# A change to a kernel

A Trainium2 kernel in raw Bass. Each change is traced through the code before it is run; then its result is given, and at the end why.

## The inputs

The reference program's inputs, by name, type and shape:

~~~text
L0_attn_x: float32 [1, 2048, 128]
L0_attn_W_in_o: float32 [128, 512]
L0_attn_b_in_o: float32 [512]
L0_attn_W_out_o: float32 [256, 128]
L0_attn_b_out_o: float32 [128]
L0_attn_W_in_i: float32 [256, 512]
L0_attn_conv_w: float32 [256, 4]
L0_attn_conv_b: float32 [256]
L0_attn_W_xp: float32 [256, 160]
L0_attn_W_dt: float32 [128, 256]
L0_attn_b_dt: float32 [256]
L0_attn_A_log: float32 [256, 16]
L0_attn_D_skip: float32 [256]
L0_attn_W_out_i: float32 [256, 256]
L0_ffn_ln1_w: float32 [128]
L0_ffn_ln1_b: float32 [128]
L0_ffn_q_w: float32 [128, 128]
L0_ffn_q_b: float32 [128]
L0_ffn_k_w: float32 [128, 128]
L0_ffn_k_b: float32 [128]
L0_ffn_v_w: float32 [128, 128]
L0_ffn_v_b: float32 [128]
L0_ffn_o_w: float32 [128, 128]
L0_ffn_o_b: float32 [128]
L0_ffn_ln2_w: float32 [128]
L0_ffn_ln2_b: float32 [128]
L0_ffn_router_w: float32 [128, 16]
L0_ffn_fc1_w: float32 [16, 128, 512]
L0_ffn_fc1_b: float32 [16, 512]
L0_ffn_fc2_w: float32 [16, 512, 128]
L0_ffn_fc2_b: float32 [16, 128]
L1_attn_Wq: float32 [128, 128]
L1_attn_Wk: float32 [128, 128]
L1_attn_Wv: float32 [128, 128]
L1_attn_Wo: float32 [128, 128]
L1_ffn_router_w: float32 [8, 128]
L1_ffn_experts_bias: float32 [8]
L1_ffn_w1: float32 [8, 128, 256]
L1_ffn_w3: float32 [8, 128, 256]
L1_ffn_w2: float32 [8, 256, 128]
L1_ffn_sw1: float32 [1, 128, 256]
L1_ffn_sw3: float32 [1, 128, 256]
L1_ffn_sw2: float32 [1, 256, 128]
~~~

## The kernel

This version passes the check below. Parts that the changes do not touch are left out, as marked.

~~~python
from contextlib import ExitStack
import concourse.bass as bass
from concourse import mybir
ALU = mybir.AluOpType
ACT = mybir.ActivationFunctionType
AX = mybir.AxisListType
F32 = mybir.dt.float32
BF16 = mybir.dt.bfloat16
I32 = mybir.dt.int32
P = 128
T = 2048
D = 128
NT = T // P
CW = 512
NC = T // CW
DI = 256
NM = DI // P
NS = 16
HALF = T // 2
EPS = 1e-5
NEG = -3.0e38
NH = 16
HD = D // NH
SCORE_SCALE = HD ** -0.5
ROWS = 9 * HD
E0, F0, CAP = 16, 512, 2 * (T // 16)
E1, F1 = 8, 256
SLOTS = E0 * CAP
def ds(i, n):
    return bass.ds(i * n, n)
def program(nc, a, out):
    with ExitStack() as ctx:
        ctx.enter_context(nc.allow_non_contiguous_dma(reason="small per-channel vectors"))
        def sb(name, shape, dt=F32):
            return ctx.enter_context(nc.sbuf_tensor(name, shape, dt))
        def sem(name):
            return ctx.enter_context(nc.semaphore(name))
        arena = sb("arena", [P, 18, T])
        extra = sb("extra", [P, 4112])
        psum_a = ctx.enter_context(nc.psum_tensor("psum_a", [P, T], F32))
        psum_b = ctx.enter_context(nc.psum_tensor("psum_b", [P, T], F32))
        psum_ab = [psum_a, psum_b]
        def slot(i):
            return arena[:, i, :]
        def pair(i):
            return arena[:, i:i + 2, :]
        def tiled(ap):
            return ap.rearrange("p (t d) -> p t d", d=D)
        ident = sb("ident", [P, P])
        ident_bf = sb("ident_bf", [P, P], BF16)
# ... lines 51 to 53 left out
        mask_q = sb("mask_q", [P, P], BF16)
# ... lines 55 to 81 left out
        NCONST = 9
# ... lines 83 to 85 left out
        NORMS = ["ln_a", "ln_b", "ln_b1", "ln_b2", "ln_c", "ln_d"]
        tile_stats, tile_aggr, var_ready, std_ready, rstd_ready, tile_normed = (
            sem(n) for n in ("tile_stats", "tile_aggr", "var_ready", "std_ready", "rstd_ready", "tile_normed"))
        def normed(name):
            return NC * (NORMS.index(name) + 1)
        def turn_normed(e, name, xn, filled):
            for c in range(NC):
                e.wait_ge(tile_normed, normed(name) - NC + c + 1)
                for t in range(4 * c, 4 * c + 4):
                    i = e.transpose(psum_a[:, t * P:(t + 1) * P], xn[:, t * P:(t + 1) * P], ident[:, :])
                i.then_inc(filled, 1)
        def read_turned(e, xT, filled, read):
            for c in range(NC):
                e.wait_ge(filled, c + 1)
                e.activation(xT[:, c * CW:(c + 1) * CW], psum_a[:, c * CW:(c + 1) * CW], ACT.Copy).then_inc(read, 1)
        counts = {"dve": 0, "act": 0, "pool": 0}
        def dve_link(e, ins):
            counts["dve"] += 1
            ins.then_inc(dve_step, 1)
            e.wait_ge(dve_step, counts["dve"])
        def act_link(e, ins):
            counts["act"] += 1
            ins.then_inc(act_step, 1)
            e.wait_ge(act_step, counts["act"])
        def pool_link(e, ins):
            counts["pool"] += 1
            ins.then_inc(pool_step, 1)
            e.wait_ge(pool_step, counts["pool"])
# ... lines 114 to 138 left out
        def norm_act(e, name):
            e.wait_ge(var_ready, NORMS.index(name) + 1)
            e.activation(spread[:, :], spread[:, :], ACT.Sqrt).then_inc(std_ready, 1)
# ... lines 142 to 201 left out
        MAMBA_LOADS = 13
        def row_of(v):
            return v.rearrange("(a n) -> a n", a=1).to_broadcast([P, v.shape[0]])
# ... lines 205 to 229 left out
        CONSTS = 12
        def mamba_pool(e):
# ... lines 232 to 235 left out
            e.tensor_tensor(tiled(x_tok), tiled(x_tok), b_out_row.unsqueeze(1).to_broadcast([P, NT, D]), ALU.add).then_inc(x_scaled, 1)
            def state(step, first=False):
                e.wait_ge(c_copied, step + 1)
                e.wait_ge(scan_done, 2 * step + 1)
                if not first:
                    e.wait_ge(y_added, 2 * step - 1)
                e.tensor_tensor(hc[:, 0, :], hs[:, 0, :], c_copy, ALU.mult).then_inc(hc0_done, 1)
# ... lines 243 to 245 left out
        def mamba_pe(e):
            e.wait_ge(consts_ready, CONSTS)
            e.wait_ge(mamba_weights_loaded, 16 * MAMBA_LOADS)
            def piece(n, emit, free=None):
                if n >= 2:
                    e.wait_ge(piece_freed, n - 1)
                emit(psum_ab[n % 2]).then_inc(piece_filled, 1)
            def transposes(ps):
                for t in range(NT):
                    i = e.transpose(ps[:, t * P:(t + 1) * P], xn[:, t * P:(t + 1) * P], ident[:, :])
                return i
            def product(lhs, rhs, m=P):
                def emit(ps):
                    for c in range(NC):
                        for k in range(len(lhs)):
                            i = e.matmul(ps[0:m, c * CW:(c + 1) * CW], lhs[k], rhs[k][:, c * CW:(c + 1) * CW],
                                         start=(k == 0), stop=(k == len(lhs) - 1))
                    return i
                return emit
# ... lines 265 to 280 left out
            for h in range(2):
                if h:
                    e.wait_ge(yg_ready, h)
                cols = slice(h * HALF, (h + 1) * HALF)
                def spread_row(r, dst, done):
                    for c in range(2):
                        i = e.matmul(dst[:, c * CW:(c + 1) * CW], select[:, bass.ds(r, 1), :].rearrange("p a b -> p (a b)"),
                                     bc_parts[:, h * HALF + c * CW:h * HALF + (c + 1) * CW], start=True, stop=True)
                    i.then_inc(done, 1)
                def add_y(m, step, start, stop):
                    e.wait_ge((hc0_done, hc1_done)[m], step + 1)
                    for c in range(2):
                        i = e.matmul(psum_b[:, m * HALF + c * CW:m * HALF + (c + 1) * CW], ident[:, :],
                                     hc[:, m, c * CW:(c + 1) * CW], start=start, stop=stop, skip_group_check=True)
                    i.then_inc(y_added, 1)
# ... lines 296 to 301 left out
                spread_row(NS, psum_a[:, HALF:T], c_spread)
                def state(n, first=False, ahead=True):
                    step = h * NS + n
                    e.wait_ge(hc1_done, step + 1)
                    e.wait_ge(c_copied, step + 1)
                    spread_row(NS + n + 1, psum_a[:, HALF:T], c_spread)
                    if ahead:
                        e.wait_ge(dBu_done, step + 2)
                        spread_row(n + 2, psum_a[:, 0:HALF], b_spread)
                    for m in range(NM):
                        add_y(m, step, first, False)
# ... lines 313 to 318 left out
                for m in range(NM):
                    add_y(m, h * NS + NS - 1, False, True)
            def out_tokens(ps):
                for t in range(NT):
                    for k in range(NM):
                        i = e.matmul(ps[:, t * P:(t + 1) * P], out_i[:, k, t * P:(t + 1) * P], w_out_o[:, k, :],
                                     start=(k == 0), stop=(k == NM - 1))
                return i
# ... lines 327 to 331 left out
        def mamba_act(e):
# ... lines 333 to 335 left out
            def read(n, dst, func, bias=None, m=P):
                e.wait_ge(piece_filled, n + 1)
                if bias is None:
                    e.activation(dst, psum_ab[n % 2][0:m, :], func).then_inc(piece_freed, 1)
                else:
                    e.activation(dst, psum_ab[n % 2][0:m, :], func, bias=bias).then_inc(piece_freed, 1)
# ... lines 342 to 366 left out
            e.wait_ge(a_ready, 1)
            def decay(h, n, b, first=False):
                if not first:
                    e.wait_ge(scan_done, 2 * (h * NS + n) - 2)
                for m in range(NM):
                    e.activation(dA[b][:, m, :], delta[:, m, h * HALF:(h + 1) * HALF], ACT.Exp,
                                 scale=a_neg[:, m, bass.ds(n, 1)]).then_inc(dA_ready, 1)
            def copy_c(step, first=False):
                e.wait_ge(c_spread, step + 1)
                if not first:
                    e.wait_ge(hc0_done, step)
                e.activation(c_copy, psum_a[:, HALF:T], ACT.Copy).then_inc(c_copied, 1)
# ... lines 379 to 388 left out
        def mamba_dve(e):
# ... lines 390 to 423 left out
            for h in range(2):
                cols = slice(h * HALF, (h + 1) * HALF)
                def weighted_input(n, b):
                    e.wait_ge(b_spread, h * NS + n + 1)
                    e.tensor_tensor(dBu[b], du[:, :, cols], psum_a[:, 0:HALF].unsqueeze(1).to_broadcast([P, NM, HALF]),
                                    ALU.mult).then_inc(dBu_done, 1)
                def state(n, b, first=False, last=False):
                    step = h * NS + n
                    e.wait_ge(dBu_done, step + 1)
                    if not first:
                        e.wait_ge(hc0_done, step)
                        e.wait_ge(hc1_done, step)
                    for m in range(NM):
                        e.wait_ge(dA_ready, 2 * step + m + 1)
                        start = 0.0 if h == 0 else carry[:, m, bass.ds(n, 1)]
                        e.tensor_tensor_scan(hs[:, m, :], dA[b][:, m, :], dBu[b][:, m, :], start, ALU.mult, ALU.add).then_inc(scan_done, 1)
                    if not last:
                        weighted_input(n + 1, 1 - b)
                    e.wait_ge(scan_done, 2 * step + 2)
                    if h == 0:
                        e.tensor_copy(carry[:, :, bass.ds(n, 1)], hs[:, :, HALF - 1:HALF])
                    e.wait_ge(c_copied, step + 1)
                    if not first:
                        e.wait_ge(y_added, 2 * step)
                    e.tensor_tensor(hc[:, 1, :], hs[:, 1, :], psum_a[:, HALF:T], ALU.mult).then_inc(hc1_done, 1)
# ... lines 449 to 466 left out
            e.wait_ge(piece_filled, 16)
            e.wait_ge(x_scaled, 1)
            e.tensor_tensor(x1, psum_ab[15 % 2][:, :], x_tok, ALU.add).then_inc(x1_ready, 1)
            e.wait_ge(x1_ready, 1)
        QT = NT
        GROUPS = []
        for c in range(NC):
            for j in range(0, 4 * c, 2):
                GROUPS.append((c, [(j, CW, 0, 0), (j + 1, CW, CW, 0)]))
            if c == 0:
                GROUPS += [(0, [(0, CW, 0, P), (1, CW, CW, 2 * P)]), (0, [(2, CW, 0, 3 * P), (3, CW, CW, 4 * P)])]
            else:
                GROUPS += [(c, [(4 * c, 4 * P, 0, P), (4 * c + 1, 3 * P, CW, P)]),
                           (c, [(4 * c + 2, 2 * P, 0, P), (4 * c + 3, P, 2 * P, P)])]
        NG = len(GROUPS)
        NP = NG // 2
        LAST = [max(g for g in range(NG) if GROUPS[g][0] == c) for c in range(NC)]
        FIRST = [min(g for g in range(NG) if GROUPS[g][0] == c) for c in range(NC)]
        MAX_PIECES = [(i, c) for i in range(QT) for c in range(i // 4 + 1)]
        NB = 3
        AHEAD_MAX = 16
        def step_order(turns, maxima=True, early=True, scores=True):
            order = []
            queue = [("max", n, 1) for n in range(AHEAD_MAX, len(MAX_PIECES))] if maxima else []
            found = len(queue)
            queue += [("max", n, 2) for n in range(AHEAD_MAX)] if early else []
            if maxima:
                queue.insert(min(found + 3, len(queue)), ("maxrow", 0, 1))
            for t in range(NG):
                g = t + 2
                if g < NG or scores:
                    order.append(("scores", g % NG, g // NG))
                share = 2 if t < NG - 2 else 1 if t == NG - 2 else 0
                order += queue[0:share]
                del queue[0:share]
                if t % 2:
                    order.append(("context", t // 2, 0))
                    for c in range(NC - 1):
                        if turns and t // 2 == LAST[c] // 2 + 1:
                            order.append(("turn", c, 0))
            return order + queue + ([("turn", NC - 1, 0)] if turns else [])
        def ring_of(order):
            return [x for x in order if x[0] in ("max", "maxrow", "turn", "skip")]
        ORDERS = [step_order(turns=False), step_order(turns=True)]
        ORDERS[1] += [("skip", 0, 0)] * (-(len(ring_of(ORDERS[0])) + len(ring_of(ORDERS[1]))) % NB)
        RINGS = [ring_of(order) for order in ORDERS]
        PAIR = sum(len(ring) for ring in RINGS)
        PAIRS = NH // 2
        LAST_ORDERS = [step_order(turns=False, early=False), step_order(turns=True, maxima=False, early=False, scores=False)]
        LAST_RINGS = [ring_of(order) for order in LAST_ORDERS]
        FIRST_RING = ([("max", n, 1) for n in range(len(MAX_PIECES))] + [("max", n, 2) for n in range(3)] + [("maxrow", 0, 1)]
                      + [("max", n, 2) for n in range(3, AHEAD_MAX)])
        AHEAD = NB + -len(FIRST_RING) % NB
        START = AHEAD + len(FIRST_RING)
        def is_last(pair):
            return isinstance(pair, int) and pair == PAIRS - 1
        def order_of(pair, b):
            return (LAST_ORDERS if is_last(pair) else ORDERS)[b]
        def rings_of(pair):
            return LAST_RINGS if is_last(pair) else RINGS
        def first_piece(pair, b):
            return START + pair * PAIR + b * len(rings_of(pair)[0])
        def phase(pair, b):
            return (START + b * len(rings_of(pair)[0])) % NB
        def turned(pair, c):
            return first_piece(pair, 1) + rings_of(pair)[1].index(("turn", c, 0)) + 1
        class Attention:
            pass
        def attention(L, x_in, norm, w_cols, wt_raw):
# ... lines 536 to 541 left out
            s.parts_stored = sem(f"att{L}_parts_stored")
            s.ring_filled = sem(f"att{L}_ring_filled")
            s.ring_freed = sem(f"att{L}_ring_freed")
            s.scores_filled = sem(f"att{L}_scores_filled")
            s.exp_done = sem(f"att{L}_exp_done")
# ... lines 547 to 564 left out
            s.q_dram = nc.dram_tensor(f"q_parts{L}", [NH, 3, HD, T], BF16).ap()
            s.k_dram = nc.dram_tensor(f"k_parts{L}", [NH, 5, HD, T], BF16).ap()
            s.m_dram = nc.dram_tensor(f"max_rows{L}", [2, 3 * QT, P], BF16).ap()
# ... lines 568 to 588 left out
        def ring(n):
            return psum_b[:, (n % NB) * CW:(n % NB + 1) * CW]
        context_bank = psum_b[:, NB * CW:(NB + 1) * CW]
        def ones_column(b):
            return b * (HD + 1) + HD
        def att_sync(e, s):
# ... lines 595 to 602 left out
            e.wait_ge(s.ones_set, 1)
            def load(q, k, h, b, done):
                for r in range(3):
                    e.dma_start(q[24 * r:24 * r + 24, b, :],
                                s.q_dram[bass.ds(h, 1), :, :, :].rearrange("a i d t -> (a i d) t")).then_inc(done, 16)
                    e.dma_start(k[24 * r:24 * r + 24, b, :],
                                s.k_dram[bass.ds(h, 1), r:r + 3, :, :].rearrange("a i d t -> (a i d) t")).then_inc(done, 16)
            def maxrow(h, b):
                e.wait_ge(s.maxrow_turned, h + 1)
                e.dma_start(s.m_dram[b, :, :], s.mrow[:, b, :]).then_inc(s.maxrow_stored, 16)
                e.wait_ge(s.maxrow_stored, 16 * (h + 1))
                e.dma_start(s.eq[ROWS:ROWS + 3, b, :], s.m_dram[b, :, :].rearrange("(i t) p -> i (t p)", i=3)).then_inc(s.maxrow_loaded[b], 16)
            def step(h, b, load_max=True):
                e.wait_ge(s.context_done, NP * h + 2)
                load(s.eq, s.ek, h + 1, 1 - b, s.e_loaded[1 - b])
                maxrow(h + 1, 1 - b)
                if load_max:
                    load(s.mq, s.mk, h + 3, 1 - b, s.m_loaded[1 - b])
            load(s.mq, s.mk, 0, 0, s.m_loaded[0])
            load(s.mq, s.mk, 1, 1, s.m_loaded[1])
            load(s.eq, s.ek, 0, 0, s.e_loaded[0])
            maxrow(0, 0)
            load(s.mq, s.mk, 2, 0, s.m_loaded[0])
            with e.Fori(0, NH // 2 - 2) as i:
                step(2 * i, 0)
# ... lines 628 to 630 left out
        def att_pool(e, s):
            e.wait_ge(s.xT_read, NC)
            e.memset(s.ek[64:ROWS + 3, :, :], 1.0).then_inc(s.ones_set, 1)
            e.wait_ge(s.ones_set, 1)
            e.memset(s.vs[:, :, :, :], 0.0).then_inc(s.staging_set, 1)
# ... lines 636 to 639 left out
            def stage(h, b):
                e.tensor_copy(s.vs[:, b, :, ones_column(b) - HD:ones_column(b)], tiled(s.v)[:, :, bass.ds(h * HD, HD)]).then_inc(s.value_staged, 1)
            def later(h, b):
                e.wait_ge(s.context_done, NP * (h - 1) + 2)
                stage(h, b)
# ... lines 645 to 649 left out
        def att_pe(e, s):
            if s.wt_raw is not None:
                e.wait_ge(tile_normed, normed(s.norm) - NC + 1)
                for i in range(4):
# ... lines 654 to 657 left out
            for n in range(2):
                for c in range(NC):
                    if n == 0:
                        e.wait_ge(s.xT_read, c + 1)
                    i = e.matmul(psum_ab[1 - n][:, c * CW:(c + 1) * CW], s.w[:, n, :], s.xT[:, c * CW:(c + 1) * CW], start=True, stop=True)
                i.then_inc(s.qkv_filled, 1)
            e.wait_ge(s.qkv_read, 1)
            for t in range(NT):
                i = e.matmul(psum_b[:, t * P:(t + 1) * P], s.xT[:, t * P:(t + 1) * P], s.w[:, 2, :], start=True, stop=True)
            i.then_inc(s.qkv_filled, 1)
            e.wait_ge(s.qkv_read, 3)
            e.sem_inc(s.ring_filled, AHEAD)
            e.sem_inc(s.context_done, 2)
            def ring_wait(at):
                e.wait_ge(s.ring_freed, at - NB + 1)
            def ring_piece(h, b, n, x):
                ps, kind, k = ring(n), x[0], x[1]
                if kind == "max":
                    i, c = MAX_PIECES[k]
                    width = min(CW, (i + 1) * P - c * CW)
                    diagonal = c == i // 4
                    m = e.matmul(ps[:, 0:width], s.mq[0:ROWS, b, i * P:(i + 1) * P], s.mk[0:ROWS, b, c * CW:c * CW + width],
                                 start=True, stop=not diagonal)
                    if diagonal:
                        m = e.matmul(ps[:, width - P:width], ident_bf[:, :], mask_q[:, :], start=False, stop=True)
                else:
                    e.wait_ge(s.maxrow_split, h + 1)
                    m = e.transpose(ps[:, 0:64].bitcast(BF16), s.mparts[:, :], ident_bf[:, :])
                m.then_inc(s.ring_filled, 1)
            def scores_group(h, b, g):
                c, blocks = GROUPS[g]
                e.wait_ge(s.exp_done, NG * h + g + 1)
                for j, width, at, masked in blocks:
                    ps = psum_a[:, (g % 2) * HALF + at:(g % 2) * HALF + at + width]
                    m = e.matmul(ps, s.ek[0:ROWS + 3, b, j * P:(j + 1) * P], s.eq[0:ROWS + 3, b, (c + 1) * CW - width:(c + 1) * CW],
                                 start=True, stop=not masked)
                    if masked:
                        m = e.matmul(ps[:, 0:masked], ident_bf[:, :], mask_k[:, CW - masked:CW], start=False, stop=True)
                m.then_inc(s.scores_filled, 1)
            def context(h, b, p):
                c = GROUPS[2 * p][0]
                e.wait_ge(s.exp_done, NG * h + 2 * p + 4)
                if 2 * p == FIRST[c]:
                    e.wait_ge(s.context_read, NC * h + c + 1)
                for g in (2 * p, 2 * p + 1):
                    for j, width, at, masked in GROUPS[g][1]:
                        k = j % 4
                        m = e.matmul(context_bank[32 * k:32 * k + 32, CW - width:CW], s.vs[:, b, j, :], s.pt[:, g % 4, at:at + width],
                                     start=(j < 4), stop=(j >= 4 * c), skip_group_check=True)
                m.then_inc(s.context_done, 1)
            def turn(pair, c, n):
                e.wait_ge(s.context_read, NC * (2 * pair + 1) + c + 2)
                for t in range(4):
                    m = e.matmul(ring(n)[:, 32 * t:32 * t + 2 * (HD + 1)], s.oe[:, c, t * P:(t + 1) * P], sum_groups[:, :],
                                 start=True, stop=True)
                m.then_inc(s.ring_filled, 1)
            def step(pair, b):
                h, idx = 2 * pair + b, 0
                for kind, k, ahead in order_of(pair, b):
                    if kind == "scores":
                        if ahead and k == 0:
                            e.wait_ge(s.e_loaded[1 - b], 96 * (pair + b + 1))
                            e.wait_ge(s.maxrow_loaded[1 - b], 16 * (pair + b + 1))
                        scores_group(h + ahead, (b + ahead) % 2, k)
                    elif kind == "context":
                        if k == 0:
                            e.wait_ge(s.value_staged, h + 1)
                        context(h, b, k)
                    else:
                        if kind == "max" and ahead == 2 and k == 0:
                            e.wait_ge(s.m_loaded[b], 96 * (pair + 2))
                        ring_wait(first_piece(pair, b) + idx)
                        if kind == "skip":
                            e.wait_ge(s.ring_filled, first_piece(pair, b) + idx)
                            e.sem_inc(s.ring_filled, 1)
                        elif kind == "turn":
                            turn(pair, k, phase(pair, b) + idx)
                        else:
                            ring_piece(h + ahead, (b + ahead) % 2, phase(pair, b) + idx, (kind, k))
                        idx += 1
            e.wait_ge(s.m_loaded[0], 96)
            for n, (kind, k, ahead) in enumerate(FIRST_RING):
                if (kind, k, ahead) == ("max", 0, 2):
                    e.wait_ge(s.m_loaded[1], 96)
                ring_wait(AHEAD + n)
                ring_piece(ahead - 1, ahead - 1, AHEAD + n, (kind, k))
            e.wait_ge(s.e_loaded[0], 96)
            e.wait_ge(s.maxrow_loaded[0], 16)
            scores_group(0, 0, 0)
            scores_group(0, 0, 1)
            with e.Fori(0, PAIRS - 1) as i:
                step(i, 0)
                step(i, 1)
            step(PAIRS - 1, 0)
            step(PAIRS - 1, 1)
            e.wait_ge(s.ring_freed, turned(PAIRS - 1, NC - 1))
            for t in range(NT):
                i = e.transpose(psum_a[:, t * P:(t + 1) * P], s.ctx[:, t * P:(t + 1) * P], ident[:, :])
# ... lines 756 to 760 left out
        def att_act(e, s):
            if s.wt_raw is not None:
                e.wait_ge(s.weights_turned, 1)
                e.activation(s.w[:, :, :].rearrange("p a n -> p (a n)"), psum_b[:, 0:4 * P], ACT.Copy).then_inc(s.weights_read, 1)
            read_turned(e, s.xT, s.xT_filled, s.xT_read)
            for n, (scale, bias) in enumerate(((SCORE_SCALE, q_b_scaled), (1.0, k_b))):
                e.wait_ge(s.qkv_filled, n + 1)
                if s.L == 0:
                    e.activation(s.full[n], psum_ab[1 - n][:, :], ACT.Identity, scale=scale, bias=bias).then_inc(s.qkv_read, 1)
                else:
                    e.activation(s.full[n], psum_ab[1 - n][:, :], ACT.Copy, scale=scale).then_inc(s.qkv_read, 1)
            if s.L == 1:
                e.wait_ge(s.qkv_filled, 3)
                e.activation(s.v, psum_b[:, :], ACT.Copy).then_inc(s.qkv_read, 1)
            e.wait_ge(s.qkv_read, 3)
            e.sem_inc(s.exp_done, 2)
            e.sem_inc(s.context_read, 1)
            def read_context(pair, c):
                e.wait_ge(s.context_done, NP * (2 * pair) + LAST[c] // 2 + 3)
                e.wait_ge(s.ring_filled, turned(pair - 1, c))
                e.activation(s.oe[:, c, :], context_bank, ACT.Copy).then_inc(s.context_read, 1)
            def exp_group(h, g):
                width = sum(w for _, w, _, _ in GROUPS[g][1])
                e.wait_ge(s.scores_filled, NG * h + g + 1)
                e.wait_ge(s.context_done, NP * h + g // 2 + 1)
                e.activation(s.pt[:, g % 4, 0:width], psum_a[:, (g % 2) * HALF:(g % 2) * HALF + width], ACT.Exp).then_inc(s.exp_done, 1)
            def step(pair, b, last=False):
                for g in range(2, NG + 2):
                    if g < NG or not last:
                        exp_group(2 * pair + b + g // NG, g % NG)
                    if b == 0 and g - 2 in LAST:
                        read_context(pair, LAST.index(g - 2))
            exp_group(0, 0)
            exp_group(0, 1)
# ... lines 795 to 801 left out
        def att_dve(e, s, finish):
# ... lines 803 to 805 left out
                dve_link(e, e.tensor_tensor(s.rest, s.full[n], parts[:, 0, :], ALU.subtract))
                dve_link(e, e.tensor_copy(parts[:, 1, :], s.rest))
                e.tensor_tensor(parts[:, 2, :], s.rest, parts[:, 1, :], ALU.subtract).then_inc(s.qk_split, 1)
                e.wait_ge(s.qk_split, n + 1)
            if s.L == 0:
                e.wait_ge(s.qkv_filled, 3)
                e.tensor_tensor(tiled(s.v), tiled(psum_b[:, :]), v_b_row.unsqueeze(1).to_broadcast([P, NT, D]), ALU.add).then_inc(s.qkv_read, 1)
            e.wait_ge(s.qkv_read, 3)
            dve_link(e, e.memset(s.mpart, NEG))
            dve_link(e, e.memset(s.mparts, 0.0))
            e.sem_inc(s.ring_freed, AHEAD)
            def link(h, k, ins):
                ins.then_inc(s.split_step, 1)
                e.wait_ge(s.split_step, 4 * h + k + 1)
            def ring_read(pair, b, ps, number, x):
                h = 2 * pair + b + x[2]
                e.wait_ge(s.ring_filled, number + 1)
                if x[0] == "max":
                    i, c = MAX_PIECES[x[1]]
                    width = min(CW, (i + 1) * P - c * CW)
                    e.tensor_reduce(s.mpart[:, i, c:c + 1], ps[:, 0:width], AX.X, ALU.max).then_inc(s.ring_freed, 1)
                    if x[1] == len(MAX_PIECES) - 1:
                        e.wait_ge(s.ring_freed, number + 1)
                        link(h, 0, e.tensor_reduce(s.mneg, s.mpart, AX.X, ALU.max, negate=True))
                        link(h, 1, e.tensor_copy(s.mparts[:, 0:16], s.mneg))
                        link(h, 2, e.tensor_tensor(s.mrest, s.mneg, s.mparts[:, 0:16], ALU.subtract))
                        link(h, 3, e.tensor_copy(s.mparts[:, 16:32], s.mrest))
                        e.tensor_tensor(s.mparts[:, 32:48], s.mrest, s.mparts[:, 16:32], ALU.subtract).then_inc(s.maxrow_split, 1)
                elif x[0] == "maxrow":
                    e.tensor_copy(s.mrow[:, (b + 1) % 2, :], ps[0:48, 0:64].bitcast(BF16)).then_inc(s.maxrow_turned, 1)
                    e.wait_ge(s.maxrow_turned, h + 1)
                    e.sem_inc(s.ring_freed, 1)
                elif x[0] == "skip":
                    e.wait_ge(s.ring_freed, number)
                    e.sem_inc(s.ring_freed, 1)
                else:
                    c = x[1]
                    got = ps[:, 0:P].rearrange("p (t k) -> p t k", k=32)[:, :, 0:2 * (HD + 1)].rearrange("p t (g j) -> p t g j", g=2)
                    e.reciprocal(s.recip[:, c % 2, :, :], got[:, :, :, HD]).then_inc(s.recip_ready, 1)
                    e.wait_ge(s.recip_ready, NC * pair + c + 1)
                    e.tensor_tensor(tiled(s.ctx)[:, 4 * c:4 * c + 4, bass.ds(2 * pair * HD, 2 * HD)].rearrange("p t (g j) -> p t g j", g=2),
                                    got[:, :, :, 0:HD], s.recip[:, c % 2, :, :].unsqueeze(3).to_broadcast([P, 4, 2, HD]),
                                    ALU.mult).then_inc(s.ring_freed, 1)
            def add_context(pair, c):
                e.wait_ge(s.context_done, NP * (2 * pair + 1) + LAST[c] // 2 + 3)
                e.tensor_tensor(s.oe[:, c, :], s.oe[:, c, :], context_bank, ALU.add).then_inc(s.context_read, 1)
            def step(pair, b):
                idx = 0
                for x in order_of(pair, b):
                    if x[0] == "context" and b == 1 and 2 * x[1] + 1 in LAST:
                        add_context(pair, LAST.index(2 * x[1] + 1))
                    elif x[0] in ("max", "maxrow", "turn", "skip"):
                        ring_read(pair, b, ring(phase(pair, b) + idx), first_piece(pair, b) + idx, x)
                        idx += 1
            for n, x in enumerate(FIRST_RING):
                ring_read(-1, 1, ring(AHEAD + n), AHEAD + n, x)
            with e.Fori(0, PAIRS - 1) as i:
                step(i, 0)
                step(i, 1)
            step(PAIRS - 1, 0)
            step(PAIRS - 1, 1)
            e.wait_ge(s.out_filled, 1)
            finish(e, s)
        hidden = slot(0)
        hidden2 = slot(2)
        att0 = attention(0, slot(2), "ln_b1", w_att[0], None)
        h_biased = sem("h_biased")
        ln1_scaled = sem("ln1_scaled")
        hidden2_ready = sem("hidden2_ready")
        ATT_LOADS = 16
        def attention_loads(e):
            names = ("q", "k", "v", "o")
            for i, n in enumerate(names):
                e.dma_start(w_att[0][:, i, :], a[f"L0_ffn_{n}_w"]).then_inc(attention_weights_loaded, 16)
                e.dma_start(w_raw[:, i, :], a[f"L1_attn_W{n}"]).then_inc(attention_weights_loaded, 16)
            for dst, src in ((q_b, "q_b"), (k_b, "k_b")):
                e.dma_start(dst, a[f"L0_ffn_{src}"].rearrange("(p a) -> p a", a=1)).then_inc(attention_weights_loaded, 16)
            for dst, src in ((ln1_w, "ln1_w"), (ln1_b, "ln1_b"), (v_b_row, "v_b"), (o_b_row, "o_b"), (ln2_w, "ln2_w"), (ln2_b, "ln2_b")):
                e.dma_start(dst, row_of(a[f"L0_ffn_{src}"])).then_inc(attention_weights_loaded, 16)
        def wide(row):
            return row.unsqueeze(1).to_broadcast([P, NT, D])
        def att0_before_dve(e):
            norm_dve(e, "ln_b", x1, hidden)
            e.wait_ge(attention_weights_loaded, 16 * ATT_LOADS)
            e.tensor_scalar(q_b_scaled, q_b, SCORE_SCALE, None, ALU.mult)
            norm_dve(e, "ln_b1", hidden, att0.xn, affine=(ln1_w, ln1_b))
        def att0_before_pool(e):
            e.wait_ge(attention_weights_loaded, 16 * ATT_LOADS)
            e.wait_ge(tile_normed, normed("ln_b1"))
            e.tensor_tensor(tiled(hidden), tiled(hidden), wide(o_b_row), ALU.add).then_inc(h_biased, 1)
            e.wait_ge(h_biased, 1)
        def att0_finish(e, s):
            e.wait_ge(h_biased, 1)
            e.tensor_tensor(hidden2, psum_b[:, :], hidden, ALU.add).then_inc(hidden2_ready, 1)
            e.wait_ge(hidden2_ready, 1)
        def top_two(e, link, logits, picks, E, expert_ids, largest, second, spare, spare2, index):
            def wide_e(v):
                return v.unsqueeze(2).to_broadcast([P, NT, E])
            source = logits
            for k, value in enumerate((largest, second)):
                link(e, e.tensor_reduce(value, source, AX.X, ALU.max))
                link(e, e.tensor_tensor(spare, source, wide_e(value), ALU.is_equal))
                link(e, e.scalar_tensor_tensor(spare, spare, -64.0, expert_ids, ALU.mult, ALU.add))
                link(e, e.tensor_reduce(index, spare, AX.X, ALU.min))
                link(e, e.tensor_scalar(index, index, 64.0, None, ALU.add))
                link(e, e.tensor_tensor(picks[k], expert_ids, wide_e(index), ALU.is_equal))
# ... lines 912 to 917 left out
        KF = F0 // P
        ST = CAP // P
# ... lines 920 to 928 left out
        small = arena[:, 12:14, :].rearrange("p a n -> p (a n)")
        def cut(at, n):
            return small[:, at:at + n]
        def by_expert(v, E=E0):
            return v.rearrange("p (t e) -> p t e", e=E)
# ... lines 934 to 937 left out
        before = cut(2560, 512).rearrange("p (t s e) -> p t s e", s=2, e=E0)
        largest, second, index, total, = (cut(3072 + 16 * i, 16) for i in range(4))
# ... lines 940 to 944 left out
        DUMP = SLOTS
        xin_dram = nc.dram_tensor("expert_inputs", [SLOTS + 2 * T, D], F32).ap()
        eout_dram = nc.dram_tensor("expert_outputs", [SLOTS + P, D], F32).ap()
# ... lines 948 to 962 left out
        def moe0_zero(e):
            e.wait_ge(zeros_set, 1)
            rows_each = 1024 // D
            for i in range(SLOTS // (P * rows_each)):
                e.dma_start(xin_dram[i * P * rows_each:(i + 1) * P * rows_each, :].rearrange("(p r) d -> p (r d)", p=P),
                            zeros[:, :]).then_inc(dram_zeroed, 16)
            e.dma_start(eout_dram[SLOTS:SLOTS + P, :], zeros[:, 0:D]).then_inc(dram_zeroed, 16)
        ZEROED = 16 * (SLOTS // (P * 8) + 1)
# ... lines 971 to 975 left out
            def weights(x, b):
                e.dma_start(fc1[:, b, :], a["L0_ffn_fc1_w"][bass.ds(x, 1), :, :].rearrange("a d f -> (a d) f")).then_inc(fc_loaded[b], 16)
                e.dma_start(fc2[:, b, :, :], a["L0_ffn_fc2_w"][bass.ds(x, 1), :, :].rearrange("a (k p) n -> p (a k) n", p=P)).then_inc(fc_loaded[b], 16)
            def inputs(x, b):
                e.dma_start(x_exp[:, b, :, :], xin_dram[bass.ds(x * CAP, CAP), :].rearrange("(s p) d -> p s d", p=P)).then_inc(x_exp_loaded[b], 16)
            def store(x, b):
                e.wait_ge(y_exp_ready, x + 1)
                e.dma_start(eout_dram[bass.ds(x * CAP, CAP), :].rearrange("(s p) d -> p s d", p=P), y_exp[:, b, :, :]).then_inc(y_exp_stored[b], 16)
# ... lines 984 to 988 left out
            def follow(x, b, more=True):
                if more:
                    e.wait_ge(x_exp_read, x + 1)
                    inputs(x + 2, b)
                store(x, b)
                if more:
                    weights(x + 2, b)
# ... lines 996 to 1018 left out
        def moe0_pe(e):
# ... lines 1020 to 1030 left out
            e.wait_ge(routed, 1)
            def up(x, pair, b, first=False):
                ps = psum_ab[b]
                e.wait_ge(x_exp_loaded[b], 16 * (pair + 1))
                for s in range(ST):
                    i = e.transpose(ps[:, s * P:(s + 1) * P], x_exp[:, b, s, :], ident[:, :])
                i.then_inc(x_exp_turned, 1)
                e.wait_ge(fc_loaded[b], 32 * (pair + 1))
                e.wait_ge(x_exp_read, x + 1)
                for k in range(KF):
                    i = e.matmul(ps[:, CW + k * CAP:CW + (k + 1) * CAP], fc1[:, b, k * P:(k + 1) * P], x_expT[:, b, :], start=True, stop=True)
                i.then_inc(h_filled, 1)
            def down(x, b):
                ps = psum_ab[b]
                e.wait_ge(h_ready, x + 1)
                for s in range(ST):
                    o = ps[:, 3 * CW + s * P:3 * CW + (s + 1) * P]
                    e.matmul(o, ones_row[:, :], fc2_b[:, ds(x, D)], start=True, stop=False)
                    for k in range(KF):
                        i = e.matmul(o, h_exp[:, b, k, s * P:(s + 1) * P], fc2[:, b, k, :], start=False, stop=(k == KF - 1))
                i.then_inc(y_filled, 1)
# ... lines 1052 to 1064 left out
            def hidden_units(x, b):
                e.wait_ge(h_filled, x + 1)
                for k in range(KF):
                    i = e.activation(h_exp[:, b, k, :], psum_ab[b][:, CW + k * CAP:CW + (k + 1) * CAP], ACT.Gelu,
                                     bias=fc1_b[:, bass.ds(x * KF + k, 1)])
                i.then_inc(h_ready, 1)
# ... lines 1071 to 1073 left out
        def moe0_dve(e):
# ... lines 1075 to 1082 left out
            def wide_e(v):
                return v.unsqueeze(2).to_broadcast([P, NT, E0])
# ... lines 1085 to 1120 left out
            def expert(x, pair, b):
                ps = psum_ab[b]
                e.wait_ge(x_exp_turned, x + 1)
                e.tensor_copy(x_expT[:, b, :], ps[:, 0:CAP]).then_inc(x_exp_read, 1)
            def outputs(x, pair, b, first=False):
                e.wait_ge(y_filled, x + 1)
                if not first:
                    e.wait_ge(y_exp_stored[b], 16 * pair)
                e.tensor_scalar(y_exp[:, b, :, :], psum_ab[b][:, 3 * CW:3 * CW + CAP].rearrange("p (s d) -> p s d", d=D),
                                1.0 - 0.2, None, ALU.mult).then_inc(y_exp_ready, 1)
            def both(i, first=False):
                expert(2 * i, i, 0)
                expert(2 * i + 1, i, 1)
                outputs(2 * i, i, 0, first)
                outputs(2 * i + 1, i, 1, first)
# ... lines 1136 to 1149 left out
        def att1_before_dve(e):
            norm_dve(e, "ln_c", x2, att1.xn)
        def att1_finish(e, s):
            e.tensor_tensor(x3, psum_b[:, :], x2, ALU.add).then_inc(x3_ready, 1)
            e.wait_ge(x3_ready, 1)
        xf, xfT = slot(2), slot(3)
        KH = F1 // P
# ... lines 1157 to 1169 left out
        UNITS = (E1 + 1) * NC
# ... lines 1171 to 1181 left out
            def weights(names, x, b):
                gate, up, down = (a[f"L1_ffn_{n}"][bass.ds(x, 1), :, :] for n in names)
                e.dma_start(w_gate[:, b, :], gate.rearrange("a d f -> (a d) f")).then_inc(expert_loaded[b], 16)
                e.dma_start(w_up[:, b, :], up.rearrange("a d f -> (a d) f")).then_inc(expert_loaded[b], 16)
                e.dma_start(w_down[:, b, :, :], down.rearrange("a (k p) n -> p (a k) n", p=P)).then_inc(expert_loaded[b], 16)
# ... lines 1187 to 1195 left out
        def moe1_pool(e):
            e.wait_ge(x3_ready, 1)
            e.iota(ids1_int, pattern=[[0, NT], [1, E1]], base=0, channel_multiplier=0).then_inc(moe1_iota, 1)
        def moe1_pe(e):
# ... lines 1200 to 1208 left out
            def gate_up(c, b, u, first):
                ps = psum_ab[c % 2]
                for m, w, k in ((1, w_up, 0), (1, w_up, 1), (0, w_gate, 1), (0, w_gate, 0)):
                    if (m, k) == (0, 0) and not first:
                        e.wait_ge(unit_added, u - 1)
                    i = e.matmul(ps[:, (KH * m + k) * CW:(KH * m + k + 1) * CW], w[:, b, k * P:(k + 1) * P],
                                 xfT[:, c * CW:(c + 1) * CW], start=True, stop=True)
                i.then_inc(units_filled, 1)
            def down(c, b, u):
                e.wait_ge(prod_ready, u + 1)
                for t in range(4):
                    for k in range(KH):
                        i = e.matmul(psum_ab[c % 2][:, t * P:(t + 1) * P], prod[:, c % 2, k, t * P:(t + 1) * P], w_down[:, b, k, :],
                                     start=(k == 0), stop=(k == KH - 1))
                i.then_inc(down_filled, 1)
            def next_unit(c, b, u, first=False):
                if c == 0:
                    e.wait_ge(expert_loaded[b], 48 * (next_unit.pair + 1))
                gate_up(c, b, u, first)
# ... lines 1228 to 1239 left out
            def expert_units(x, b, pair, nxt):
                for c in range(1, NC):
                    next_unit(c, b, NC * x + c)
                    down(c - 1, b, NC * x + c - 1)
                next_unit.pair = nxt
                next_unit(0, 1 - b, NC * (x + 1))
                down(NC - 1, b, NC * x + NC - 1)
# ... lines 1247 to 1254 left out
        def moe1_act(e):
# ... lines 1256 to 1260 left out
            e.activation(share1, share1, ACT.Exp).then_inc(gap_exp, 1)
            def unit(c, u, first=False):
                e.wait_ge(units_filled, u + 1)
                if not first:
                    e.wait_ge(prod_ready, u - 1)
                e.activation(silu_g[:, c % 2, :], psum_ab[c % 2][:, 0:KH * CW], ACT.Silu).then_inc(silu_ready, 1)
# ... lines 1267 to 1271 left out
        def moe1_dve(e):
# ... lines 1273 to 1284 left out
            def wide_e(v):
                return v.unsqueeze(2).to_broadcast([P, NT, E1])
# ... lines 1287 to 1290 left out
            e.wait_ge(weights1_ready, 1)
            def product(c, u, first=False):
                e.wait_ge(silu_ready, u + 1)
                if not first:
                    e.wait_ge(down_filled, u - 1)
                e.tensor_tensor(prod[:, c % 2, :, :].rearrange("p k n -> p (k n)"), silu_g[:, c % 2, :],
                                psum_ab[c % 2][:, KH * CW:2 * KH * CW], ALU.mult).then_inc(prod_ready, 1)
            def add(c, x, u):
                e.wait_ge(down_filled, u + 1)
                for k in range(4):
                    t = 4 * c + k
                    i = e.scalar_tensor_tensor(x3[:, t * D:(t + 1) * D], psum_ab[c % 2][:, k * P:(k + 1) * P],
                                               weight1[:, t, bass.ds(x, 1)], x3[:, t * D:(t + 1) * D], ALU.mult, ALU.add)
                i.then_inc(unit_added, 1)
# ... lines 1305 to 1333 left out
        def _(e):
            e.memset(zeros[:, :], 0.0).then_inc(zeros_set, 1)
            constants_pool(e)
            mamba_pool(e)
            att0_before_pool(e)
            att_pool(e, att0)
            moe0_pool(e)
            att_pool(e, att1)
            moe1_pool(e)
        @block.scalar
        def _(e):
            mamba_act(e)
            norm_act(e, 'ln_b')
            norm_act(e, 'ln_b1')
            att_act(e, att0)
            moe0_act(e)
            norm_act(e, 'ln_c')
            att_act(e, att1)
            moe1_act(e)
        @block.vector
        def _(e):
            mamba_dve(e)
            att0_before_dve(e)
            att_dve(e, att0, att0_finish)
            moe0_dve(e)
            att1_before_dve(e)
            att_dve(e, att1, att1_finish)
            moe1_dve(e)
        @block.tensor
        def _(e):
            mamba_pe(e)
            att_pe(e, att0)
            moe0_pe(e)
            att_pe(e, att1)
            moe1_pe(e)
_INS = [
# ... lines 1370 to 1377 left out
_OUTS = [((1, 2048, 128), 'float32')]
def kernel(**inputs):
# ... lines 1380 to 1385 left out
    for name in _INS:
        v = _np.ascontiguousarray(inputs[name])
        arrays[f"in_{name}_dram"] = v
        args[name] = nc.dram_tensor(f"in_{name}_dram", v.shape, _mybir.dt.from_np(v.dtype), kind="ExternalInput").ap()
    shape, dtype = _OUTS[0]
    out = nc.dram_tensor("out_0_dram", shape, _mybir.dt.from_np(_np.dtype(dtype)), kind="ExternalOutput").ap()
# ... lines 1392 to 1395 left out
~~~

## The check

Each version is built for the chip and then run in the instruction-level simulator with its race detector on. The run must end, and the outputs must be finite and agree with the reference within bounds. A version can fail by a data race, a semaphore race, a deadlock, NaN or inf, wrong values, a read of memory that it has not written, or a refusal by the build. The simulator fills memory that was never written with NaN and refuses most reads of bytes that still belong to an earlier tile.

## Change 1, to the kernel above

~~~diff
--- before.py
+++ after.py
@@ -482,35 +482,44 @@
         NP = NG // 2
         LAST = [max(g for g in range(NG) if GROUPS[g][0] == c) for c in range(NC)]
         FIRST = [min(g for g in range(NG) if GROUPS[g][0] == c) for c in range(NC)]
-        MAX_PIECES = [(i, c) for i in range(QT) for c in range(i // 4 + 1)]
+        MAX_PIECES = [[(0, 0, P, 0), (1, 0, 2 * P, P)]]
+        MAX_PIECES += [[(i, c, min(CW, (i + 1) * P - c * CW), 0)] for i in range(2, QT) for c in range(i // 4 + 1)]
         NB = 3
-        AHEAD_MAX = 16
+        AHEAD_MAX = 18
         def step_order(turns, maxima=True, early=True, scores=True):
+            def vector_time(x):
+                if x[0] == "max":
+                    return sum(60 + b[2] for b in MAX_PIECES[x[1]]) + (900 if x[1] == len(MAX_PIECES) - 1 else 0)
+                return 200
             order = []
             queue = [("max", n, 1) for n in range(AHEAD_MAX, len(MAX_PIECES))] if maxima else []
             found = len(queue)
             queue += [("max", n, 2) for n in range(AHEAD_MAX)] if early else []
             if maxima:
                 queue.insert(min(found + 3, len(queue)), ("maxrow", 0, 1))
+            total = sum(vector_time(x) for x in queue) + (NC * 600 if turns else 0)
+            done = 0
             for t in range(NG):
                 g = t + 2
                 if g < NG or scores:
                     order.append(("scores", g % NG, g // NG))
-                share = 2 if t < NG - 2 else 1 if t == NG - 2 else 0
-                order += queue[0:share]
-                del queue[0:share]
+                while len(queue) > 2 and done < total * (t + 1) / NG:
+                    done += vector_time(queue[0])
+                    order.append(queue.pop(0))
                 if t % 2:
                     order.append(("context", t // 2, 0))
+                    if turns and t in LAST:
+                        done += 600
                     for c in range(NC - 1):
                         if turns and t // 2 == LAST[c] // 2 + 1:
                             order.append(("turn", c, 0))
             return order + queue + ([("turn", NC - 1, 0)] if turns else [])
         def ring_of(order):
-            return [x for x in order if x[0] in ("max", "maxrow", "turn", "skip")]
+            return [x for x in order if x[0] in ("max", "maxrow", "turn")]
         ORDERS = [step_order(turns=False), step_order(turns=True)]
-        ORDERS[1] += [("skip", 0, 0)] * (-(len(ring_of(ORDERS[0])) + len(ring_of(ORDERS[1]))) % NB)
         RINGS = [ring_of(order) for order in ORDERS]
         PAIR = sum(len(ring) for ring in RINGS)
+        assert PAIR % NB == 0
         PAIRS = NH // 2
         LAST_ORDERS = [step_order(turns=False, early=False), step_order(turns=True, maxima=False, early=False, scores=False)]
         LAST_RINGS = [ring_of(order) for order in LAST_ORDERS]
@@ -673,13 +682,12 @@
             def ring_piece(h, b, n, x):
                 ps, kind, k = ring(n), x[0], x[1]
                 if kind == "max":
-                    i, c = MAX_PIECES[k]
-                    width = min(CW, (i + 1) * P - c * CW)
-                    diagonal = c == i // 4
-                    m = e.matmul(ps[:, 0:width], s.mq[0:ROWS, b, i * P:(i + 1) * P], s.mk[0:ROWS, b, c * CW:c * CW + width],
-                                 start=True, stop=not diagonal)
-                    if diagonal:
-                        m = e.matmul(ps[:, width - P:width], ident_bf[:, :], mask_q[:, :], start=False, stop=True)
+                    for i, c, width, at in MAX_PIECES[k]:
+                        diagonal = c == i // 4
+                        m = e.matmul(ps[:, at:at + width], s.mq[0:ROWS, b, i * P:(i + 1) * P], s.mk[0:ROWS, b, c * CW:c * CW + width],
+                                     start=True, stop=not diagonal)
+                        if diagonal:
+                            m = e.matmul(ps[:, at + width - P:at + width], ident_bf[:, :], mask_q[:, :], start=False, stop=True)
                 else:
                     e.wait_ge(s.maxrow_split, h + 1)
                     m = e.transpose(ps[:, 0:64].bitcast(BF16), s.mparts[:, :], ident_bf[:, :])
@@ -727,10 +735,7 @@
                         if kind == "max" and ahead == 2 and k == 0:
                             e.wait_ge(s.m_loaded[b], 96 * (pair + 2))
                         ring_wait(first_piece(pair, b) + idx)
-                        if kind == "skip":
-                            e.wait_ge(s.ring_filled, first_piece(pair, b) + idx)
-                            e.sem_inc(s.ring_filled, 1)
-                        elif kind == "turn":
+                        if kind == "turn":
                             turn(pair, k, phase(pair, b) + idx)
                         else:
                             ring_piece(h + ahead, (b + ahead) % 2, phase(pair, b) + idx, (kind, k))
@@ -821,9 +826,9 @@
                 h = 2 * pair + b + x[2]
                 e.wait_ge(s.ring_filled, number + 1)
                 if x[0] == "max":
-                    i, c = MAX_PIECES[x[1]]
-                    width = min(CW, (i + 1) * P - c * CW)
-                    e.tensor_reduce(s.mpart[:, i, c:c + 1], ps[:, 0:width], AX.X, ALU.max).then_inc(s.ring_freed, 1)
+                    for i, c, width, at in MAX_PIECES[x[1]]:
+                        m = e.tensor_reduce(s.mpart[:, i, c:c + 1], ps[:, at:at + width], AX.X, ALU.max)
+                    m.then_inc(s.ring_freed, 1)
                     if x[1] == len(MAX_PIECES) - 1:
                         e.wait_ge(s.ring_freed, number + 1)
                         link(h, 0, e.tensor_reduce(s.mneg, s.mpart, AX.X, ALU.max, negate=True))
@@ -834,9 +839,6 @@
                 elif x[0] == "maxrow":
                     e.tensor_copy(s.mrow[:, (b + 1) % 2, :], ps[0:48, 0:64].bitcast(BF16)).then_inc(s.maxrow_turned, 1)
                     e.wait_ge(s.maxrow_turned, h + 1)
-                    e.sem_inc(s.ring_freed, 1)
-                elif x[0] == "skip":
-                    e.wait_ge(s.ring_freed, number)
                     e.sem_inc(s.ring_freed, 1)
                 else:
                     c = x[1]
@@ -854,7 +856,7 @@
                 for x in order_of(pair, b):
                     if x[0] == "context" and b == 1 and 2 * x[1] + 1 in LAST:
                         add_context(pair, LAST.index(2 * x[1] + 1))
-                    elif x[0] in ("max", "maxrow", "turn", "skip"):
+                    elif x[0] in ("max", "maxrow", "turn"):
                         ring_read(pair, b, ring(phase(pair, b) + idx), first_piece(pair, b) + idx, x)
                         idx += 1
             for n, x in enumerate(FIRST_RING):
~~~

### Trace

1. The hunks, in order.
 - `MAX_PIECES` becomes a list of lists; query tiles 0 and 1 share one piece (`psum_b` ring bank, columns 0:384). `AHEAD_MAX` goes from 16 to 18.
 - `step_order` now spreads ring items by `vector_time` with `while len(queue) > 2`, instead of by `share`. It sets the PE and Vector order around `ring_filled`, `ring_freed`, `maxrow_split`, `maxrow_turned`, `maxrow_loaded`.
 - The "skip" item and its padding go; `assert PAIR % NB == 0` comes.
 - `ring_piece` loops over the blocks of a piece (PE, ring bank, `s.mq`, `s.mk`).
 - PE `step` loses the skip branch.
 - `ring_read` loops `tensor_reduce` into `s.mpart`, with one increment of `ring_freed`; its skip branch goes.
 - The Vector `step` filter loses "skip".

2. Piece count. Old: 4*(1+2+3+4) = 40. New: 1 for tiles 0 and 1, 2 for tiles 2 and 3, then 4*2+4*3+4*4 = 36, so 39. The piece indices are 0 to 38. The largest `AHEAD_MAX` index, 17, is tile i=10, c=0; 18 is i=10, c=1.

3. Does the ring arithmetic still close? `FIRST_RING` has 39+3+1+15 = 58 items. `AHEAD = 3 + (-58 % 3)` = 5 and `START` = 63. PE and Vector seed `ring_filled` and `ring_freed` with 5. Piece 5 waits for `ring_freed >= 3` and piece 7 for 5, both met by the seed; piece 8 reuses bank 2 and waits for 6, the real release of piece 5. The Vector side waits for `ring_filled >= 6` for piece 5. Consistent.

4. Does `PAIR` satisfy the assert? Each ordinary order has 21 + 18 + 1 = 40 ring items, the second 4 turns more: 80+4 = 84, and 84 % 3 = 0. `phase(pair, 0)` = 63 % 3 = 0 and `phase(pair, 1)` = 103 % 3 = 1, constant over pairs. For the last pair, ring 0 has 21+1 = 22 items, `phase` = 85 % 3 = 1, and `first_piece(7, 1)` = 63+588+22 = 673, also 1 mod 3. The skip is not needed.

5. Two groups in one bank. Piece 0 issues (0,0,128,0) with `start=True`, then its mask into 0:128 with `stop=True`, then (1,0,256,128) with `start=True`, then its mask into 256:384. The Trainium skill's PSUM page says that a starting matmul clears written bits over the whole bank but leaves the data. Group 0 accumulates no more after that clear, so its sums stay. The two groups never interleave, and matmuls start and complete in program order. This closes.

6. Does the single increment cover both reductions? `m.then_inc(s.ring_freed, 1)` sits on the second `tensor_reduce`; the Vector queue is strict FIFO, and the first reduction is ahead of it in the same engine. They write `mpart[:, 0, 0:1]` and `mpart[:, 1, 0:1]`, disjoint. `mneg` is computed only after piece 38 with `e.wait_ge(s.ring_freed, number + 1)`, so it follows both.

7. Groups: c=0 gives 2, c=1 gives 4, c=2 gives 6, c=3 gives 8, so `NG` = 20, `NP` = 10, `LAST` = [1, 5, 11, 19]. All are odd, so `t in LAST` is reached in the `t % 2` branch.

8. `ORDERS[0]` by hand. Costs of maxima 18 to 38: seventeen of 572, plus 444+188+316+444, plus 900, giving 12016. Costs of 0 to 17: 504+444+572+572+188+572+316+572+444+1144+1144+188+1144+316+572 = 8692. With 200 for maxrow, `total` = 20908, about 1045 a turn. At t=0 `done` passes 1045 after items 18, 19 and 20 (572+444+572 = 1588). Maxrow follows 12016+504+444+572 = 13536, reached near t=12. The next head's `("scores", 0, 1)` comes at t=18. Maxrow is before it.

9. `ORDERS[1]`: `total` = 23308, about 1165 a turn. Before its loop ends at t=12, `done` must reach 15150, of which 1800 is turn time (t = 1, 5, 11); that allows maxrow at about t=12, again before t=18. The two items left at the end are early ones (maxima 16 and 17, ahead 2), which nothing earlier in the step needs.

10. `LAST_ORDERS[0] = step_order(turns=False, early=False)`. The queue starts with 21 maxima (18..38), `found` = 21. No early items are added. `queue.insert(min(24, 21), ...)` puts maxrow at index 21, last. The queue has 22 items.

11. The loop guard is `while len(queue) > 2`. So it can pop 20 at most, leaving `("max", 38, 1)` and `("maxrow", 0, 1)`. `return order + queue` places both after all 20 turns, hence after t=18, where `if g < NG or scores` appends `("scores", 0, 1)` (g=20, `scores` True). In the old code two a turn emptied the queue by t=10, before that point.

12. Does anything wait in between? PE `step(7, 0)` meets `("scores", 0, 1)` with `ahead` 1 and `k` 0 and runs `e.wait_ge(s.maxrow_loaded[1 - b], 16 * (pair + b + 1))`, that is `maxrow_loaded[1] >= 128`. Each odd head adds 16; heads 1, 3, ..., 13 give 112. The eighth comes from head 15.

13. Can head 15's row be loaded sooner? Sync `maxrow(15, 1)` begins with `e.wait_ge(s.maxrow_turned, 16)`. `maxrow_turned` gets 1 from `FIRST_RING` and 2 from each of pairs 0 to 6: 15. The sixteenth follows the Vector read of the maxrow piece of `step(7, 0)`, which waits for `ring_filled` from the PE transpose. That transpose is behind the PE's own blocked wait, in the same in-order stream. Piece 38 of head 15, which `maxrow_split >= 16` needs, is behind it too. Part of `att_sync` is left out, but the printed `maxrow` is the path that raises `maxrow_loaded`, and head 15's row cannot exist before max piece 38.

14. So PE waits for sync, sync waits for Vector, Vector waits for PE. No other engine breaks this cycle, and no timing changes it: it follows from the list order alone.

15. The remaining places. `turned(-1, c)` in `read_context` is at most `START` = 63, which `FIRST_RING` reaches before any score, so it causes no stall. `LAST_ORDERS[1]` has an empty queue; its four turns are as before. Reuse of `s.mq` by the load of head h+3 stays behind `maxrow(h + 1, ...)`, after all of head h+1's maxima.

16. Weighing. The merged piece, the ring seeds and the pair length hold. The guard that keeps two items back is harmless where early items fill the tail, but in the last pair's first head it holds back the final maximum and the maxrow that the same step's `("scores", 0, 1)` depends on. The expected failure is a hang in attention 0 at pair 7, certain on every schedule, with no earlier fault seen.

Verdict before the run: it deadlocks (chance of passing: 3 in 100).

### Result

The version deadlocked.

~~~text
DeadlockException: Deadlock detected!
simulate(): machine quiescent with 15 timeline(s) still parked — deadlock:
  Core 0: DVE waits for PE, PE waits for SP, SP waits for DVE.
  The program has branches, so an instruction said to be still to come may never run.
  Core 0: DVE is stuck at I-3555 (TensorReduce, kernel.py:830): att0_ring_filled (Sem145) is 671 and must be >= 672. 
~~~

## Trying a fix

Steps 11 to 14 found this fault. The message's TensorReduce needs att0_ring_filled at 672 but has 671: from first_piece(7, 0) = 651, twenty items ran and maximum 38 is held back. Both withheld items must precede ("scores", 0, 1) at t=18; removing the guard alone leaves maxrow until t=19.

~~~diff
--- before.py
+++ after.py
@@ -504,5 +504,5 @@
                 if g < NG or scores:
                     order.append(("scores", g % NG, g // NG))
-                while len(queue) > 2 and done < total * (t + 1) / NG:
+                while len(queue) > (2 if early else 0) and done < total * (t + 1) / (NG if early else NG - 4):
                     done += vector_time(queue[0])
                     order.append(queue.pop(0))
~~~

For LAST_ORDERS[0] the total is 12216, and the limit reaches it at t=15. Before maxrow `done` is 12016, so the queue is empty by then, ahead of t=18. LAST_ORDERS[1] has nothing queued, and the ordinary orders stay as traced. Ring counts and phases do not change, because only positions move. The remaining risk is a later fault hidden by the hang, perhaps in left-out lines or in attention 1. Chance of passing: 91 in 100.

The patched version passed the check.

The run confirms that both attentions end with correct values; the patched version was not run on a chip. The patch cures the fault by moving pieces within `LAST_ORDERS[0]` and adds no wait. It gives up part of the even spread over all 20 turns in that order, and the ordinary orders keep theirs. No run tested the guard or the divisor alone, so the need for both rests on arithmetic.

## Why change 1 failed

The rule comes from the code: an engine stream blocked at `wait_ge` does not reach its later instructions, so any instruction of the same stream that the awaited count depends on, directly or through other engines, must be issued before that wait. Here PE's matmul for maximum 38 and its transpose for maxrow stand after its wait for `maxrow_loaded`. Before the change, two ring items a turn placed the last pair's maxrow ahead of the next head's scores. The Trainium skill's debugging page lists unsatisfiable semaphore waits as a cause of hangs, so a chip would hang too.

The trace in hindsight. The forecast was right. Steps 10 to 14 decided it.

Step 11 is false in "emptied the queue by t=10": the old queue held 24 maxima and maxrow, 25 items, so two a turn empty it at t=12. Step 9 is one turn early in "at about t=12": `done` is 15336 before maxrow, above 15150, so it goes out at t=13, still before turn 18.

Step 16 blames the guard alone. It suffices for this hang, but the pacing by `NG` would keep maxrow late by itself. Step 13 noted that `att_sync` is partly left out; the message settles SP's place in the cycle. The passing run of the patched version agrees with steps 3 to 6 on the merged piece and the removed skip, in the simulator.

To carry over. When a change re-paces a static issue order, list every variant of the order, the shortened last ones included, and check that each item lands before the wait in the same stream that depends on it, under every limit that can hold items back (here the count guard and the time budget).
